# First version of a hand-synchronised, software-pipelined kernel for layernorm, 16-head stablemax attention and a top-2-of-4 expert FFN over 32 batches

A Trainium2 kernel in raw Bass, reviewed for correctness before it was run.

## The reference

~~~python
import numpy as np
import jax
import jax.numpy as jnp
def _softmax(x, axis=-1):
    return jax.nn.softmax(x, axis=axis)
def _gelu(x):
    return jax.nn.gelu(x, approximate=True)
def _silu(x):
    return jax.nn.silu(x)
def _sigmoid(x):
    return jax.nn.sigmoid(x)
def _layernorm(x, axis=-1, eps=1e-05):
    m = jnp.mean(x, axis=axis, keepdims=True)
    v = jnp.var(x, axis=axis, keepdims=True)
    return (x - m) / jnp.sqrt(v + eps)
def _scatter_add(tgt, idx, src, axis=0):
    return tgt.at[idx].add(src)
def _segment_sum(src, seg, n):
    return jax.ops.segment_sum(src, seg, n)
kernel_name = 'mk_seq_preln_d1_jaxref_r8_f59ed2'
def setup_inputs(seed: int=0):
    np.random.seed(seed)
    _w = jnp.asarray
    def _L0_attn_setup():
        import jax, jax.numpy as jnp
        import numpy as np
        NUM_HEADS = 16
        def _stablemax3_s(x):
            pos = 1.0 + x * (1.0 + 0.5 * x * (1.0 + x / 3.0))
            neg = 1.0 / (1.0 - x * (1.0 - 0.5 * x * (1.0 - x / 3.0)))
            return jnp.where(x >= 0, pos, neg)
        def stablemax3(logits, axis=-1):
            logits = logits - jnp.max(logits, axis=axis, keepdims=True)
            s = _stablemax3_s(logits)
            return s / jnp.sum(s, axis=axis, keepdims=True)
        key = jax.random.key(seed)
        k1, k2, k3 = jax.random.split(key, 3)
        B, S, D = (2, 256, 128)
        x = jax.random.normal(k1, (B, S, D), dtype=jnp.float32)
        w_qkv = jax.random.normal(k2, (3 * D, D), dtype=jnp.float32) * 0.02
        w_out = jax.random.normal(k3, (D, D), dtype=jnp.float32) * 0.02
        b_out = jnp.zeros((D,), dtype=jnp.float32)
        return {'x': x, 'w_qkv': w_qkv, 'w_out': w_out, 'b_out': b_out}
    _L0_attn_in = _L0_attn_setup()
    def _L0_ffn_setup():
        import jax, jax.numpy as jnp
        import numpy as np
        B, S, D, F, E, K = (4, 256, 128, 512, 4, 2)
        key = jax.random.key(seed)
        k = jax.random.split(key, 6)
        x = jax.random.normal(k[0], (B, S, D), jnp.float32)
        router_w = jax.random.normal(k[1], (D, E), jnp.float32) * D ** (-0.5)
        router_b = jnp.zeros((E,), jnp.float32)
        w1 = jax.random.normal(k[2], (E, D, F), jnp.float32) * 0.02
        w3 = jax.random.normal(k[3], (E, D, F), jnp.float32) * 0.02
        w2 = jax.random.normal(k[4], (E, F, D), jnp.float32) * 0.02
        return {'x': x, 'router_w': router_w, 'router_b': router_b, 'w1': w1, 'w3': w3, 'w2': w2}
    _L0_ffn_in = _L0_ffn_setup()
    _d = {'L0_attn_x': _L0_attn_in['x'], 'L0_attn_w_qkv': _L0_attn_in['w_qkv'], 'L0_attn_w_out': _L0_attn_in['w_out'], 'L0_attn_b_out': _L0_attn_in['b_out'], 'L0_ffn_router_w': _L0_ffn_in['router_w'], 'L0_ffn_router_b': _L0_ffn_in['router_b'], 'L0_ffn_w1': _L0_ffn_in['w1'], 'L0_ffn_w3': _L0_ffn_in['w3'], 'L0_ffn_w2': _L0_ffn_in['w2']}
    _x0 = _d['L0_attn_x']
    _d['L0_attn_x'] = jax.random.normal(jax.random.fold_in(jax.random.key(seed), 1), (32, 256, 128), dtype=_x0.dtype)
    del _x0
    return _d
def reference(L0_attn_x, L0_attn_w_qkv, L0_attn_w_out, L0_attn_b_out, L0_ffn_router_w, L0_ffn_router_b, L0_ffn_w1, L0_ffn_w3, L0_ffn_w2):
    def _L0_attn_ref(x, w_qkv, w_out, b_out):
        import jax, jax.numpy as jnp
        import numpy as np
        NUM_HEADS = 16
        def _stablemax3_s(x):
            pos = 1.0 + x * (1.0 + 0.5 * x * (1.0 + x / 3.0))
            neg = 1.0 / (1.0 - x * (1.0 - 0.5 * x * (1.0 - x / 3.0)))
            return jnp.where(x >= 0, pos, neg)
        def stablemax3(logits, axis=-1):
            logits = logits - jnp.max(logits, axis=axis, keepdims=True)
            s = _stablemax3_s(logits)
            return s / jnp.sum(s, axis=axis, keepdims=True)
        B, S, D = x.shape
        H = NUM_HEADS
        hd = D // H
        scale = hd ** (-0.5)
        qkv = x @ w_qkv.T
        qkv = qkv.reshape(B, S, 3, H, hd)
        qkv = jnp.transpose(qkv, (2, 0, 3, 1, 4))
        q, k, v = (qkv[0], qkv[1], qkv[2])
        attn = jnp.einsum('bhsd,bhtd->bhst', q, k) * scale
        attn = stablemax3(attn, axis=-1)
        out = jnp.einsum('bhst,bhtd->bhsd', attn, v)
        out = jnp.transpose(out, (0, 2, 1, 3)).reshape(B, S, D)
        return out @ w_out.T + b_out
    def _L0_ffn_ref(x, router_w, router_b, w1, w3, w2):
        import jax, jax.numpy as jnp
        import numpy as np
        B, S, D, F, E, K = (4, 256, 128, 512, 4, 2)
        b, s, d = x.shape
        T = b * s
        e = router_w.shape[1]
        xf = x.reshape(T, d)
        logits = xf @ router_w + router_b
        probs = jax.nn.softmax(logits, axis=-1)
        top_p, top_i = jax.lax.top_k(probs, K)
        top_p = top_p / jnp.sum(top_p, axis=-1, keepdims=True)
        gates = jnp.zeros((T, e), xf.dtype).at[jnp.arange(T)[:, None], top_i].add(top_p)
        h = jax.nn.silu(jnp.einsum('td,edf->etf', xf, w1)) * jnp.einsum('td,edf->etf', xf, w3)
        expert_out = jnp.einsum('etf,efd->etd', h, w2)
        out = jnp.einsum('te,etd->td', gates, expert_out)
        return out.reshape(b, s, d)
    x = L0_attn_x
    x = x + _L0_attn_ref(_layernorm(x, axis=-1), L0_attn_w_qkv, L0_attn_w_out, L0_attn_b_out)
    x = x + _L0_ffn_ref(_layernorm(x, axis=-1), L0_ffn_router_w, L0_ffn_router_b, L0_ffn_w1, L0_ffn_w3, L0_ffn_w2)
    return x
_drawn_inputs = setup_inputs
def setup_inputs(seed=0):
    import zlib
    import numpy as np
    out = dict(_drawn_inputs(seed))
    spreads = {'L0_attn_b_out': (0.0, 0.1), 'L0_ffn_router_b': (0.0, 0.8)}
    factors = {'L0_attn_w_qkv': 8.0,
     'L0_attn_w_out': 8.0,
     'L0_ffn_router_w': 8.0,
     'L0_ffn_w1': 6.373,
     'L0_ffn_w3': 6.343,
     'L0_ffn_w2': 6.352}
    for name, (base, spread) in spreads.items():
        noise = np.random.default_rng([zlib.crc32(name.encode()), seed]).standard_normal(out[name].shape)
        drawn = base * np.exp(spread * noise) if base else spread * noise
        out[name] = jnp.asarray(drawn.astype(out[name].dtype))
    for name, factor in factors.items():
        out[name] = (out[name] * factor).astype(out[name].dtype)
    return out
~~~

## The kernel

A first version; none has passed the check yet.

The kernel runs the whole pre-norm layer on one core as a skewed pipeline. In step n it normalises batch n+2, projects and finds score maxima for n+1, weights values for n, projects attention and routes for n-1, and runs experts for n-2. The stablemax cubic is evaluated as (W²+3)·W+2 with W = max − logit + 1, where the max enters the score matmul through two extra contraction rows. Scores, router and expert up-projections use float32r operands split into high and low parts to keep near-fp32 accuracy. Each engine has a static prologue, a runtime loop over batch pairs and a static epilogue, all ordered by counting semaphores.

~~~python
import concourse.bass as bass
from concourse import mybir
from contextlib import ExitStack
def attention_then_experts_kernel(nc: bass.Bass, x: bass.AP, w_qkv: bass.AP, w_out: bass.AP, b_out: bass.AP,
                                  router_w: bass.AP, router_b: bass.AP, w1: bass.AP, w3: bass.AP, w2: bass.AP,
                                  out: bass.AP):
    F32 = mybir.dt.float32
    F32R = mybir.dt.float32r
    ALU = mybir.AluOpType
    ACT = mybir.ActivationFunctionType
    AX = mybir.AxisListType
    B, S, D = x.shape
    E, _, F = w1.shape
    H = 16
    HD = D // H
    SCALE = float(HD) ** -0.5
    EPS = 1e-5
    C = S // 128
    G = H // 4
    FB = F // 128
    NB = E * FB
    U = G * C
    MROW = 96
    KROWS = MROW + 2
    UP = NB // 2
    scratch = nc.dram_tensor("qk_scratch", [4, 128, S], F32).ap()
    def row_to_all(ap, n):
        return bass.AP(ap.tensor, ap.offset, [[0, 128], [1, n]])
    ctx = ExitStack()
    with ctx:
        def sb(name, shape, dt=F32):
            return ctx.enter_context(nc.sbuf_tensor(name, shape, dt))
        def sem(name):
            return ctx.enter_context(nc.semaphore(name))
        ident = sb("ident", [128, 128])
        proj_T = sb("proj_T", [128, 4, D])
        w1_hi = sb("w1_hi", [128, E, F], F32R)
        w1_lo = sb("w1_lo", [128, E, F], F32R)
        w3_hi = sb("w3_hi", [128, E, F], F32R)
        w3_lo = sb("w3_lo", [128, E, F], F32R)
        w2_sb = sb("w2_sb", [128, NB, D])
        rw_raw = sb("rw_raw", [128, E])
        rw_hi = sb("rw_hi", [128, E], F32R)
        rw_lo = sb("rw_lo", [128, E], F32R)
        b_out_all = sb("b_out_all", [128, D])
        router_b_all = sb("router_b_all", [128, E])
        earlier = sb("earlier", [128, E, E])
        x_in = sb("x_in", [128, C, D])
        xn = sb("xn", [128, C, D])
        xn_T = sb("xn_T", [128, S])
        qk_split = sb("qk_split", [128, 4, S], F32R)
        q_stack = [sb(f"q_stack{i}", [128, H, S], F32R) for i in range(2)]
        k_stack = [sb(f"k_stack{i}", [128, H, S], F32R) for i in range(2)]
        v_pad = [sb(f"v_pad{i}", [128, C, H, 32]) for i in range(2)]
        mx = sb("mx", [128, C, H])
        m_split = sb("m_split", [H, 2, S], F32R)
        w_sq = sb("w_sq", [128, 2, 4 * S])
        poly = sb("poly", [128, U, 4 * S])
        o_T = sb("o_T", [128, G, S])
        den_r = sb("den_r", [128, C, H])
        attn = sb("attn", [128, C, D])
        attn_T = sb("attn_T", [128, S])
        x_res = sb("x_res", [128, C, D])
        x_resb = sb("x_resb", [128, C, D])
        y_acc = [sb(f"y_acc{i}", [128, C, D]) for i in range(2)]
        two = sb("two", [128, 1])
        stats = sb("stats", [128, 2 * C, 6])
        mean_var = sb("mean_var", [128, 2 * C, 2])
        eps_all = sb("eps_all", [128, 2 * C])
        minus_half = sb("minus_half", [128, 2 * C])
        three_halves = sb("three_halves", [128, 2 * C])
        half_var = sb("half_var", [128, 2 * C])
        var_eps = sb("var_eps", [128, 2 * C])
        ln_var = sb("ln_var", [128, 2 * C])
        rstd0 = sb("rstd0", [128, 2 * C])
        newton = sb("newton", [128, 2 * C])
        rstd = sb("rstd", [128, 2 * C])
        xn2 = sb("xn2", [128, C, D])
        xn2_hi = sb("xn2_hi", [128, S], F32R)
        xn2_lo = sb("xn2_lo", [128, S], F32R)
        silu_a = sb("silu_a", [128, 2, 2 * S])
        hid = sb("hid", [128, NB, S])
        logits = sb("logits", [128, C, E])
        top_l = sb("top_l", [128, C])
        shifted = sb("shifted", [128, C, E])
        exp_l = sb("exp_l", [128, C, E])
        above = sb("above", [128, C, E, E])
        equal = sb("equal", [128, C, E, E])
        rank = sb("rank", [128, C, E])
        chosen = sb("chosen", [128, C, E])
        chosen_sum = sb("chosen_sum", [128, C])
        chosen_r = sb("chosen_r", [128, C])
        gates = [sb(f"gates{i}", [128, C, E]) for i in range(2)]
        sc = ctx.enter_context(nc.psum_tensor("sc", [128, 2, 4 * S], F32))
        up_a = ctx.enter_context(nc.psum_tensor("up_a", [128, 2 * S], F32))
        up_b = ctx.enter_context(nc.psum_tensor("up_b", [128, 2 * S], F32))
        pv = ctx.enter_context(nc.psum_tensor("pv", [128, 2, S], F32))
        misc = ctx.enter_context(nc.psum_tensor("misc", [128, 512], F32))
        ld_w = sem("ld_w")
        ident_ok = sem("ident_ok")
        consts_ok = sem("consts_ok")
        consts_v = sem("consts_v")
        q_blank = sem("q_blank")
        k_blank = sem("k_blank")
        split_ok = sem("split_ok")
        wT_full = sem("wT_full")
        proj_ok = sem("proj_ok")
        x_loaded = sem("x_loaded")
        xr_loaded = sem("xr_loaded")
        xres_ok = sem("xres_ok")
        agg_ok = sem("agg_ok")
        var_ok = sem("var_ok")
        lnv_ok = sem("lnv_ok")
        rstd0_ok = sem("rstd0_ok")
        newton_step = sem("newton_step")
        rstd_ok = sem("rstd_ok")
        xn_ok = sem("xn_ok")
        xn2_ok = sem("xn2_ok")
        xnT_full = sem("xnT_full")
        xnT_ok = sem("xnT_ok")
        qk_full = sem("qk_full")
        qk_hi_ok = sem("qk_hi_ok")
        qk_ok = sem("qk_ok")
        v_full = sem("v_full")
        v_ok = sem("v_ok")
        qk_stored = sem("qk_stored")
        stacked = [sem(f"stacked{i}") for i in range(2)]
        s_full = sem("s_full")
        s_used = sem("s_used")
        mT_full = sem("mT_full")
        m_hi_ok = sem("m_hi_ok")
        m_ok = sem("m_ok")
        m_stacked = [sem(f"m_stacked{i}") for i in range(2)]
        w_full = sem("w_full")
        sq_ok = sem("sq_ok")
        poly_ok = sem("poly_ok")
        ln_ok = sem("ln_ok")
        p_ok = sem("p_ok")
        pv_full = sem("pv_full")
        o_ok0 = sem("o_ok0")
        o_ok1 = sem("o_ok1")
        oq_full = sem("oq_full")
        den_ok = sem("den_ok")
        attn_ok = sem("attn_ok")
        attnT_full = sem("attnT_full")
        attnT_ok = sem("attnT_ok")
        res_full = sem("res_full")
        y_ok = sem("y_ok")
        xn2T_full = sem("xn2T_full")
        xn2_hi_ok = sem("xn2_hi_ok")
        xn2_lo_ok = sem("xn2_lo_ok")
        lg_full = sem("lg_full")
        lg_ok = sem("lg_ok")
        shift_ok = sem("shift_ok")
        exp_ok = sem("exp_ok")
        route_step = sem("route_step")
        gates_ok = sem("gates_ok")
        a_full = sem("a_full")
        silu_ok = sem("silu_ok")
        b_full = sem("b_full")
        hid_ok = sem("hid_ok")
        down_full = sem("down_full")
        acc_ok = sem("acc_ok")
        stored = [sem(f"stored{i}") for i in range(2)]
        ROUTE = 6
        def no(i, off):
            return 2 * i + off
        def has(i, off):
            return not isinstance(i, int) or 0 <= no(i, off) < B
        def after(eng, s, count):
            if not isinstance(count, int) or count > 0:
                eng.wait_ge(s, count)
        def pair_count(i, off, each):
            return (i + off // 2 + 1) * each
        def over_batches(eng, half_a, half_b):
            for n in range(-2, 2):
                half_a(n // 2, n % 2)
                half_b(n // 2, n % 2)
            with eng.Fori(1, B // 2 - 1) as i:
                for off in range(2):
                    half_a(i, off)
                    half_b(i, off)
            for n in range(B - 2, B + 2):
                half_a(n // 2, n % 2)
                half_b(n // 2, n % 2)
        block = ctx.enter_context(nc.Block())
        @block.sync
        def _(sp):
            sp.dma_start(poly[:, 4, 0:3 * D].rearrange("p (s d) -> p s d", s=3),
                         w_qkv.rearrange("(s o) d -> o s d", s=3)).then_inc(ld_w, 16)
            sp.dma_start(poly[:, 4, 3 * D:4 * D], w_out).then_inc(ld_w, 16)
            sp.dma_start(b_out_all[:], row_to_all(b_out, D)).then_inc(ld_w, 16)
            sp.dma_start(router_b_all[:], row_to_all(router_b, E)).then_inc(ld_w, 16)
            sp.dma_start(rw_raw[:], router_w).then_inc(ld_w, 16)
            sp.dma_start(poly[:, 0:2, :].rearrange("p a (b f) -> p (a b) f", b=2),
                         w1.rearrange("e d f -> d e f")).then_inc(ld_w, 16)
            sp.dma_start(poly[:, 2:4, :].rearrange("p a (b f) -> p (a b) f", b=2),
                         w3.rearrange("e d f -> d e f")).then_inc(ld_w, 16)
            sp.dma_start(w2_sb[:], w2.rearrange("e (c p) d -> p (e c) d", p=128)).then_inc(ld_w, 16)
            def value(v):
                if not isinstance(v, int):
                    sp.compute_val(v)
                return v
            def address(offset):
                value(offset)
                value(offset * 4)
                return offset
            def batch_at(t, offset):
                return bass.AP(t.tensor, offset, [[D, 128], [128 * D, C], [1, D]])
            def first_half(i, off):
                n = no(i, off)
                par = (off + 1) % 2
                xn_used, x_from, y_from = value(n + 2), address((n + 2) * S * D), address(n * S * D)
                split, scratch_read, w_used = value(n + 2), value(pair_count(i, off, 128)), value(U * n)
                stored_qk, res_used = value(16 * (n + 2)), value(n)
                if has(i, off + 2):
                    after(sp, xn_ok, xn_used)
                    sp.dma_start(x_in[:], batch_at(x, x_from)).then_inc(x_loaded, 16)
                if has(i, off + 1):
                    after(sp, qk_ok, split)
                    after(sp, stacked[1 - par], scratch_read)
                    sp.dma_start(scratch.rearrange("a p t -> p a t"), qk_split[:].bitcast(F32)).then_inc(qk_stored, 16)
                    after(sp, w_full, w_used)
                    sp.wait_ge(qk_stored, stored_qk)
                    if isinstance(i, int) and 0 <= n + 1 < 2:
                        sp.wait_ge(q_blank, n + 2)
                        sp.wait_ge(k_blank, 2 * (n + 2))
                    for stack, parts in ((q_stack, (0, 0, 1, 1)), (k_stack, (2, 3, 2, 3))):
                        for r, part in enumerate(parts):
                            sp.dma_start(stack[par][HD * r:HD * (r + 1), :, :].bitcast(F32),
                                         scratch[part].rearrange("(h d) t -> d h t", d=HD)).then_inc(stacked[par], 16)
                if has(i, off):
                    after(sp, xres_ok, res_used)
                    sp.dma_start(x_res[:], batch_at(x, y_from)).then_inc(xr_loaded, 16)
            def second_half(i, off):
                n = no(i, off)
                m_split_at, added, out_at = value(n + 2), value(E * C * (n - 1)), address((n - 2) * S * D)
                if has(i, off + 1):
                    par = (off + 1) % 2
                    sp.wait_ge(m_ok, m_split_at)
                    for a in range(2):
                        sp.dma_start(q_stack[par][MROW + a:MROW + a + 1, :, :].bitcast(F32),
                                     m_split[:, a, :].bitcast(F32)).then_inc(m_stacked[par], 16)
                if has(i, off - 2):
                    par = off % 2
                    sp.wait_ge(acc_ok, added)
                    sp.dma_start(batch_at(out, out_at), y_acc[par][:]).then_inc(stored[par], 16)
            over_batches(sp, first_half, second_half)
            for par in range(2):
                sp.wait_ge(stored[par], 16 * (B // 2))
        @block.gpsimd
        def _(pool):
            nc.gpsimd.memset(ident[:], 0.0).then_inc(consts_ok, 1)
            nc.gpsimd.memset(earlier[:], 1.0).then_inc(consts_ok, 1)
            nc.gpsimd.memset(eps_all[:], EPS)
            nc.gpsimd.memset(minus_half[:], -0.5)
            nc.gpsimd.memset(three_halves[:], 1.5).then_inc(consts_ok, 1)
            pool.wait_ge(consts_ok, 3)
            nc.gpsimd.affine_select(out=ident[:], in_=ident[:], compare_op=ALU.not_equal, fill=1.0, base=0,
                                    pattern=[[-1, 128]], channel_multiplier=1).then_inc(ident_ok, 1)
            nc.gpsimd.affine_select(out=earlier[:], in_=earlier[:], compare_op=ALU.is_ge, fill=0.0, base=-1,
                                    pattern=[[1, E], [-1, E]], channel_multiplier=0).then_inc(consts_ok, 1)
            pool.wait_ge(consts_ok, 4)
            for par in range(2):
                nc.gpsimd.memset(k_stack[par][0:MROW].bitcast(F32), 0.0).then_inc(k_blank, 1)
                pool.wait_ge(k_blank, 2 * par + 1)
                nc.gpsimd.memset(k_stack[par][MROW:KROWS].bitcast(F32), 1.0).then_inc(k_blank, 1)
                pool.wait_ge(k_blank, 2 * par + 2)
            pool.wait_ge(ld_w, 16 * 8)
            def first_half(i, off):
                if has(i, off):
                    m = no(i, off)
                    pool.wait_ge(xr_loaded, 16 * (m + 1))
                    after(pool, y_ok, C * m)
                    for c in range(C):
                        last = nc.gpsimd.tensor_tensor(x_resb[:, c, :], x_res[:, c, :], b_out_all[:], ALU.add)
                    last.then_inc(xres_ok, 1)
            def second_half(i, off):
                lo, hi = (0 if has(i, off - 1) else C), (2 * C if has(i, off + 2) else C)
                if lo < hi:
                    k = no(i, off) + 2
                    s = slice(lo, hi)
                    pool.wait_ge(agg_ok, k + 1)
                    nc.gpsimd.tensor_tensor(var_eps[:, s], mean_var[:, s, 1], eps_all[:, s], ALU.add).then_inc(var_ok, 1)
                    pool.wait_ge(var_ok, k + 1)
                    nc.gpsimd.tensor_tensor(half_var[:, s], var_eps[:, s], minus_half[:, s],
                                            ALU.mult).then_inc(newton_step, 1)
                    pool.wait_ge(rstd0_ok, k + 1)
                    nc.gpsimd.tensor_tensor(newton[:, s], rstd0[:, s], rstd0[:, s], ALU.mult).then_inc(newton_step, 1)
                    pool.wait_ge(newton_step, 4 * k + 2)
                    nc.gpsimd.tensor_tensor(newton[:, s], newton[:, s], half_var[:, s], ALU.mult).then_inc(newton_step, 1)
                    pool.wait_ge(newton_step, 4 * k + 3)
                    nc.gpsimd.tensor_tensor(newton[:, s], newton[:, s], three_halves[:, s],
                                            ALU.add).then_inc(newton_step, 1)
                    pool.wait_ge(newton_step, 4 * k + 4)
                    nc.gpsimd.tensor_tensor(rstd[:, s], rstd0[:, s], newton[:, s], ALU.mult).then_inc(rstd_ok, 1)
            over_batches(pool, first_half, second_half)
        @block.scalar
        def _(act):
            def first_half(i, off):
                n = no(i, off)
                if has(i, off - 1):
                    act.wait_ge(pv_full, G * n)
                    after(act, oq_full, C * (n - 1))
                    nc.scalar.copy(o_T[:, 2:4, :], pv[:]).then_inc(o_ok1, 1)
                if has(i, off + 1):
                    m = n + 1
                    act.wait_ge(xnT_full, m + 1)
                    after(act, v_full, m)
                    nc.scalar.copy(xn_T[:], misc[:, 0:S]).then_inc(xnT_ok, 1)
                for u in range(U):
                    if has(i, off - 2):
                        k = UP * (n - 2) + u
                        act.wait_ge(a_full, k + 1)
                        after(act, hid_ok, k - 1 if u > 1 else k - u)
                        nc.scalar.activation(silu_a[:, u % 2, :], up_a[:], ACT.Silu).then_inc(silu_ok, 1)
                    if has(i, off):
                        k = U * n + u
                        act.wait_ge(w_full, k + 1)
                        after(act, poly_ok, k - 1 if u > 1 else k - u)
                        nc.scalar.activation(w_sq[:, u % 2, :], sc[:, u % 2, :], ACT.Square).then_inc(sq_ok, 1)
                    if u == 0 and has(i, off + 1):
                        m = n + 1
                        act.wait_ge(qk_full, m + 1)
                        after(act, qk_stored, 16 * m)
                        nc.scalar.copy(qk_split[:, 0, :], misc[:, 0:S])
                        nc.scalar.mul(qk_split[:, 2, :], misc[:, S:2 * S], -SCALE).then_inc(qk_hi_ok, 1)
                    if u == 1 and has(i, off + 1):
                        m, par = n + 1, (off + 1) % 2
                        act.wait_ge(v_full, m + 1)
                        act.wait_ge(consts_v, 4)
                        after(act, pv_full, G * (m - 1))
                        for c in range(C):
                            last = nc.scalar.copy(v_pad[par][:, c, :, 0:HD],
                                                  misc[:, c * D:(c + 1) * D].rearrange("p (h d) -> p h d", d=HD))
                        last.then_inc(v_ok, 1)
                    if u == 5 and has(i, off - 1):
                        m = n - 1
                        act.wait_ge(attnT_full, m + 1)
                        after(act, res_full, m)
                        nc.scalar.copy(attn_T[:], misc[:, 0:S]).then_inc(attnT_ok, 1)
            def second_half(i, off):
                n = no(i, off)
                lo, hi = (0 if has(i, off - 1) else C), (2 * C if has(i, off + 2) else C)
                if lo < hi:
                    k = n + 2
                    s = slice(lo, hi)
                    act.wait_ge(var_ok, k + 1)
                    nc.scalar.activation(ln_var[:, s], var_eps[:, s], ACT.Ln).then_inc(lnv_ok, 1)
                    act.wait_ge(lnv_ok, k + 1)
                    after(act, rstd_ok, k)
                    nc.scalar.activation(rstd0[:, s], ln_var[:, s], ACT.Exp, scale=-0.5).then_inc(rstd0_ok, 1)
                def log_of(g):
                    act.wait_ge(poly_ok, U * n + C * (g + 1))
                    nc.scalar.activation(poly[:, C * g:C * (g + 1), :], poly[:, C * g:C * (g + 1), :], ACT.Ln,
                                         bias=two[:]).then_inc(ln_ok, 1)
                def weights_of(g):
                    act.wait_ge(ln_ok, G * n + g + 1)
                    nc.scalar.activation(poly[:, C * g:C * (g + 1), :], poly[:, C * g:C * (g + 1), :], ACT.Exp,
                                         scale=-1.0).then_inc(p_ok, 1)
                if has(i, off):
                    log_of(0)
                for g in range(G):
                    if has(i, off):
                        if g + 1 < G:
                            log_of(g + 1)
                        weights_of(g)
                    if g == 0 and has(i, off - 1):
                        m = n - 1
                        act.wait_ge(xn2T_full, m + 1)
                        after(act, b_full, UP * m)
                        after(act, lg_full, m)
                        nc.scalar.copy(xn2_hi[:], misc[:, 0:S]).then_inc(xn2_hi_ok, 1)
                    if g == 2 and has(i, off - 1):
                        m = n - 1
                        act.wait_ge(shift_ok, m + 1)
                        nc.scalar.activation(exp_l[:], shifted[:], ACT.Exp).then_inc(exp_ok, 1)
            act.wait_ge(consts_v, 4)
            over_batches(act, first_half, second_half)
        @block.vector
        def _(dve):
            nc.vector.memset(two[:], 2.0).then_inc(consts_v, 1)
            for par in range(2):
                nc.vector.memset(q_stack[par][0:MROW].bitcast(F32), 0.0).then_inc(q_blank, 1)
            for par in range(2):
                nc.vector.memset(v_pad[par][:], 0.0)
            nc.vector.memset(gates[0][:], 0.0).then_inc(consts_v, 1)
            dve.wait_ge(consts_v, 2)
            for par in range(2):
                nc.vector.memset(v_pad[par][:, :, :, HD], 1.0).then_inc(consts_v, 1)
            dve.wait_ge(wT_full, 1)
            nc.vector.tensor_copy(proj_T[:].rearrange("p s d -> p (s d)"), misc[:]).then_inc(proj_ok, 1)
            dve.wait_ge(ld_w, 16 * 8)
            raw1 = poly[:, 0:2, :].rearrange("p a n -> p (a n)")
            raw3 = poly[:, 2:4, :].rearrange("p a n -> p (a n)")
            splits = ((w1_hi[:].rearrange("p e f -> p (e f)"), w1_lo[:].rearrange("p e f -> p (e f)"), raw1),
                      (w3_hi[:].rearrange("p e f -> p (e f)"), w3_lo[:].rearrange("p e f -> p (e f)"), raw3),
                      (rw_hi[:], rw_lo[:], rw_raw[:]))
            for k, (hi, lo, raw) in enumerate(splits):
                nc.vector.tensor_copy(hi, raw).then_inc(split_ok, 1)
                dve.wait_ge(split_ok, 2 * k + 1)
                nc.vector.tensor_tensor(lo, raw, hi.bitcast(F32), ALU.subtract).then_inc(split_ok, 1)
            def first_half(i, off):
                n = no(i, off)
                for u in range(U):
                    if has(i, off):
                        k = U * n + u
                        dve.wait_ge(sq_ok, k + 1)
                        if u % C == 0:
                            after(dve, pv_full, G * (n - 1) + u // C + 1)
                        nc.vector.scalar_tensor_tensor(poly[:, u, :], w_sq[:, u % 2, :], 3.0, sc[:, u % 2, :],
                                                       ALU.add, ALU.mult).then_inc(poly_ok, 1)
                    if has(i, off - 2):
                        k = UP * (n - 2) + u
                        dve.wait_ge(b_full, k + 1)
                        dve.wait_ge(silu_ok, k + 1)
                        if u == 0:
                            after(dve, down_full, E * (n - 2))
                        nc.vector.tensor_tensor(hid[:, 2 * u:2 * u + 2, :].rearrange("p a t -> p (a t)"),
                                                silu_a[:, u % 2, :], up_b[:], ALU.mult).then_inc(hid_ok, 1)
                    if u == 0 and has(i, off + 1):
                        m = n + 1
                        dve.wait_ge(qk_hi_ok, m + 1)
                        nc.vector.tensor_tensor(qk_split[:, 1, :], misc[:, 0:S], qk_split[:, 0, :].bitcast(F32),
                                                ALU.subtract)
                        nc.vector.scalar_tensor_tensor(qk_split[:, 3, :], misc[:, S:2 * S], -SCALE,
                                                       qk_split[:, 2, :].bitcast(F32), ALU.mult,
                                                       ALU.subtract).then_inc(qk_ok, 1)
                    if u in (2, 3) and has(i, off - 1):
                        m, c = n - 1, u - 2
                        by_head = misc[:].rearrange("p (h e) -> p h e", e=32)
                        dve.wait_ge(oq_full, C * m + c + 1)
                        nc.vector.reciprocal(den_r[:, c, :], by_head[:, :, HD]).then_inc(den_ok, 1)
                        dve.wait_ge(den_ok, C * m + c + 1)
                        after(dve, attnT_full, m)
                        nc.vector.tensor_tensor(attn[:, c, :].rearrange("p (h d) -> p h d", d=HD),
                                                by_head[:, :, 0:HD],
                                                den_r[:, c, :].unsqueeze(2).to_broadcast([128, H, HD]),
                                                ALU.mult).then_inc(attn_ok, 1)
                    if u == 6 and has(i, off - 1):
                        m, par = n - 1, (off - 1) % 2
                        dve.wait_ge(res_full, m + 1)
                        dve.wait_ge(xres_ok, m + 1)
                        after(dve, stored[par], pair_count(i, off - 3, 16))
                        for c in range(C):
                            nc.vector.tensor_tensor(y_acc[par][:, c, :], misc[:, c * D:(c + 1) * D],
                                                    x_resb[:, c, :], ALU.add).then_inc(y_ok, 1)
            def second_half(i, off):
                n = no(i, off)
                lo, hi = (0 if has(i, off - 1) else C), (2 * C if has(i, off + 2) else C)
                k = n + 2
                if lo < hi:
                    if has(i, off + 2):
                        dve.wait_ge(x_loaded, 16 * (n + 3))
                    if has(i, off - 1):
                        dve.wait_ge(y_ok, C * n)
                    after(dve, rstd_ok, k)
                    for s in range(lo, hi):
                        src = y_acc[(off - 1) % 2][:, s, :] if s < C else x_in[:, s - C, :]
                        nc.vector.bn_stats(stats[:, s, :], src)
                    nc.vector.drain()
                    for s in range(lo, hi):
                        last = nc.vector.bn_aggr(mean_var[:, s, :], stats[:, s, :])
                    last.then_inc(agg_ok, 1)
                def scores_max(u):
                    g, c = u // C, u % C
                    dve.wait_ge(s_full, U * (n + 1) + u + 1)
                    if u == 0:
                        after(dve, mT_full, n + 1)
                    nc.vector.tensor_reduce(mx[:, c, 4 * g:4 * g + 4],
                                            sc[:, u % 2, :].rearrange("p (j t) -> p j t", j=4), AX.X, ALU.min,
                                            negate=True).then_inc(s_used, 1)
                def normalise():
                    dve.wait_ge(rstd_ok, k + 1)
                    for s in range(lo, hi):
                        if s == 0:
                            after(dve, xn2T_full, n - 1)
                        if s == C:
                            after(dve, xnT_full, n + 2)
                        dst, src = ((xn2[:, s, :], y_acc[(off - 1) % 2][:, s, :]) if s < C
                                    else (xn[:, s - C, :], x_in[:, s - C, :]))
                        ins = nc.vector.tensor_scalar(dst, src, mean_var[:, s, 0:1], rstd[:, s:s + 1], ALU.subtract,
                                                      ALU.mult)
                        if s == C - 1:
                            ins.then_inc(xn2_ok, 1)
                        if s == 2 * C - 1:
                            ins.then_inc(xn_ok, 1)
                def add_expert(e):
                    m, par = n - 2, off % 2
                    dve.wait_ge(down_full, E * m + e + 1)
                    bank = (up_a, up_b)[e % 2]
                    for c in range(C):
                        after(dve, acc_ok, E * C * m + C * e - (C - 1) + c if e else 0)
                        nc.vector.scalar_tensor_tensor(y_acc[par][:, c, :], bank[:, c * D:(c + 1) * D],
                                                       gates[par][:, c, e:e + 1], y_acc[par][:, c, :], ALU.mult,
                                                       ALU.add).then_inc(acc_ok, 1)
                def route_logits():
                    m = n - 1
                    dve.wait_ge(lg_full, m + 1)
                    for c in range(C):
                        last = nc.vector.tensor_tensor(logits[:, c, :], misc[:, c * E:(c + 1) * E], router_b_all[:],
                                                       ALU.add)
                    last.then_inc(lg_ok, 1)
                    dve.wait_ge(lg_ok, m + 1)
                    nc.vector.tensor_reduce(top_l[:], logits[:], AX.X, ALU.max).then_inc(route_step, 1)
                    dve.wait_ge(route_step, ROUTE * m + 1)
                    after(dve, exp_ok, m)
                    nc.vector.tensor_tensor(shifted[:], logits[:], top_l[:].unsqueeze(2).to_broadcast([128, C, E]),
                                            ALU.subtract).then_inc(shift_ok, 1)
                    for c in range(C):
                        l_j = logits[:, c, :].unsqueeze(1).to_broadcast([128, E, E])
                        l_i = logits[:, c, :].unsqueeze(2).to_broadcast([128, E, E])
                        nc.vector.tensor_tensor(above[:, c], l_j, l_i, ALU.is_gt)
                        last = nc.vector.tensor_tensor(equal[:, c], l_j, l_i, ALU.is_equal)
                    last.then_inc(route_step, 1)
                    dve.wait_ge(route_step, ROUTE * m + 2)
                    for c in range(C):
                        last = nc.vector.tensor_tensor(equal[:, c], equal[:, c], earlier[:], ALU.mult)
                    last.then_inc(route_step, 1)
                    dve.wait_ge(route_step, ROUTE * m + 3)
                    nc.vector.tensor_tensor(above[:].rearrange("p c i j -> p (c i j)"),
                                            above[:].rearrange("p c i j -> p (c i j)"),
                                            equal[:].rearrange("p c i j -> p (c i j)"), ALU.add).then_inc(route_step, 1)
                    dve.wait_ge(route_step, ROUTE * m + 4)
                    nc.vector.tensor_reduce(rank[:], above[:], AX.X, ALU.add).then_inc(route_step, 1)
                def route_gates():
                    m, par = n - 1, (off - 1) % 2
                    dve.wait_ge(route_step, ROUTE * m + 5)
                    dve.wait_ge(exp_ok, m + 1)
                    nc.vector.scalar_tensor_tensor(chosen[:], rank[:], 1.5, exp_l[:], ALU.is_lt,
                                                   ALU.mult).then_inc(gates_ok, 1)
                    dve.wait_ge(gates_ok, 3 * m + 1)
                    nc.vector.tensor_reduce(chosen_sum[:], chosen[:], AX.X, ALU.add).then_inc(gates_ok, 1)
                    dve.wait_ge(gates_ok, 3 * m + 2)
                    nc.vector.reciprocal(chosen_r[:], chosen_sum[:]).then_inc(gates_ok, 1)
                    dve.wait_ge(gates_ok, 3 * m + 3)
                    nc.vector.tensor_tensor(gates[par][:], chosen[:],
                                            chosen_r[:].unsqueeze(2).to_broadcast([128, C, E]),
                                            ALU.mult).then_inc(route_step, 1)
                for u in range(U):
                    if has(i, off + 1):
                        scores_max(u)
                    if u == 1 and lo < hi:
                        normalise()
                    if u % 2 == 1 and u < U - 1 and has(i, off - 2):
                        if u == 1:
                            after(dve, route_step, ROUTE * (n - 1))
                        add_expert(u // 2)
                    if u == 4 and has(i, off - 1):
                        m = n - 1
                        dve.wait_ge(xn2_hi_ok, m + 1)
                        nc.vector.tensor_tensor(xn2_lo[:], misc[:, 0:S], xn2_hi[:].bitcast(F32),
                                                ALU.subtract).then_inc(xn2_lo_ok, 1)
                if has(i, off - 1):
                    route_logits()
                if has(i, off + 1):
                    m = n + 1
                    dve.wait_ge(mT_full, m + 1)
                    after(dve, m_stacked[off % 2], pair_count(i, off, 32))
                    nc.vector.tensor_scalar(m_split[:, 0, :], misc[0:H, 0:S], 1.0, None, ALU.add).then_inc(m_hi_ok, 1)
                    dve.wait_ge(m_hi_ok, m + 1)
                    nc.vector.scalar_tensor_tensor(m_split[:, 1, :], misc[0:H, 0:S], 1.0,
                                                   m_split[:, 0, :].bitcast(F32), ALU.add,
                                                   ALU.subtract).then_inc(m_ok, 1)
                if has(i, off):
                    dve.wait_ge(pv_full, G * n + 2)
                    after(dve, oq_full, C * n)
                    nc.vector.tensor_copy(o_T[:, 0:2, :], pv[:]).then_inc(o_ok0, 1)
                if has(i, off - 2):
                    add_expert(E - 1)
                if has(i, off - 1):
                    route_gates()
            dve.wait_ge(consts_ok, 4)
            over_batches(dve, first_half, second_half)
        @block.tensor
        def _(pe):
            pe.wait_ge(ident_ok, 1)
            pe.wait_ge(ld_w, 16 * 8)
            for s in range(4):
                last = nc.tensor.transpose(misc[:, s * D:(s + 1) * D], poly[:, 4, s * D:(s + 1) * D], ident[:])
            last.then_inc(wT_full, 1)
            pe.wait_ge(proj_ok, 1)
            pe.wait_ge(split_ok, 6)
            pe.wait_ge(k_blank, 4)
            pe.wait_ge(q_blank, 2)
            def exact(dst, lhs, rhs):
                terms = ((0, 0), (0, 1), (1, 0))
                for k, (a, b) in enumerate(terms):
                    last = nc.tensor.matmul(dst, lhs[a], rhs[b], start=(k == 0), stop=(k == len(terms) - 1))
                return last
            def first_half(i, off):
                n = no(i, off)
                if has(i, off + 1):
                    m = n + 1
                    pe.wait_ge(xn_ok, m + 1)
                    after(pe, m_ok, m)
                    for c in range(C):
                        last = nc.tensor.transpose(misc[:, c * 128:(c + 1) * 128], xn[:, c, :], ident[:])
                    last.then_inc(xnT_full, 1)
                for u in range(U):
                    if has(i, off - 2):
                        m = n - 2
                        k = UP * m + u
                        after(pe, silu_ok, k)
                        if u == 0:
                            after(pe, acc_ok, E * C * m)
                            pe.wait_ge(xn2_lo_ok, m + 1)
                        for half in range(2):
                            e, f = divmod(2 * u + half, FB)
                            fs = slice(f * 128, (f + 1) * 128)
                            last = exact(up_a[:, half * S:(half + 1) * S], (w1_hi[:, e, fs], w1_lo[:, e, fs]),
                                         (xn2_hi[:], xn2_lo[:]))
                        last.then_inc(a_full, 1)
                    if has(i, off):
                        par = off % 2
                        k = U * n + u
                        g, c = u // C, u % C
                        if u < 2:
                            pe.wait_ge(s_used, U * (n + 1) - 1 + u)
                        else:
                            pe.wait_ge(poly_ok, k - 1)
                        if u == 0:
                            pe.wait_ge(m_stacked[par], pair_count(i, off, 32))
                        for j in range(4):
                            last = nc.tensor.matmul(sc[:, u % 2, j * S:(j + 1) * S],
                                                    k_stack[par][0:KROWS, 4 * g + j, c * 128:(c + 1) * 128],
                                                    q_stack[par][0:KROWS, 4 * g + j, :], start=True, stop=True)
                        last.then_inc(w_full, 1)
                    if has(i, off - 2):
                        m = n - 2
                        k = UP * m + u
                        after(pe, hid_ok, k)
                        for half in range(2):
                            e, f = divmod(2 * u + half, FB)
                            fs = slice(f * 128, (f + 1) * 128)
                            last = exact(up_b[:, half * S:(half + 1) * S], (w3_hi[:, e, fs], w3_lo[:, e, fs]),
                                         (xn2_hi[:], xn2_lo[:]))
                        last.then_inc(b_full, 1)
                    if u == 0 and has(i, off + 1):
                        m = n + 1
                        pe.wait_ge(xnT_ok, m + 1)
                        nc.tensor.matmul(misc[:, 0:S], proj_T[:, 0, :], xn_T[:], start=True, stop=True)
                        nc.tensor.matmul(misc[:, S:2 * S], proj_T[:, 1, :], xn_T[:], start=True,
                                         stop=True).then_inc(qk_full, 1)
                    if u == 1 and has(i, off + 1):
                        m = n + 1
                        pe.wait_ge(qk_ok, m + 1)
                        for c in range(C):
                            last = nc.tensor.matmul(misc[:, c * D:(c + 1) * D], xn_T[:, c * 128:(c + 1) * 128],
                                                    proj_T[:, 2, :], start=True, stop=True)
                        last.then_inc(v_full, 1)
                    if u in (2, 3) and has(i, off - 1):
                        m, c = n - 1, u - 2
                        if c == 0:
                            pe.wait_ge(o_ok1, m + 1)
                            pe.wait_ge(o_ok0, m + 1)
                            if has(i, off + 1):
                                pe.wait_ge(v_ok, n + 2)
                            else:
                                pe.wait_ge(lg_ok, m)
                        else:
                            pe.wait_ge(attn_ok, C * m + c)
                        for g in range(G):
                            last = nc.tensor.transpose(misc[:, g * 128:(g + 1) * 128],
                                                       o_T[:, g, c * 128:(c + 1) * 128], ident[:])
                        last.then_inc(oq_full, 1)
                    if u == 4 and has(i, off - 1):
                        m = n - 1
                        pe.wait_ge(attn_ok, C * (m + 1))
                        for c in range(C):
                            last = nc.tensor.transpose(misc[:, c * 128:(c + 1) * 128], attn[:, c, :], ident[:])
                        last.then_inc(attnT_full, 1)
                    if u == 5 and has(i, off - 1):
                        m = n - 1
                        pe.wait_ge(attnT_ok, m + 1)
                        for c in range(C):
                            last = nc.tensor.matmul(misc[:, c * D:(c + 1) * D], attn_T[:, c * 128:(c + 1) * 128],
                                                    proj_T[:, 3, :], start=True, stop=True)
                        last.then_inc(res_full, 1)
            def second_half(i, off):
                n = no(i, off)
                def scores(u):
                    m, par = n + 1, (off + 1) % 2
                    g, c = u // C, u % C
                    if u < 2:
                        after(pe, poly_ok, U * m - 1 + u)
                        if u == 0:
                            pe.wait_ge(stacked[par], pair_count(i, off + 1, 128))
                    else:
                        pe.wait_ge(s_used, U * m + u - 1)
                    for j in range(4):
                        last = nc.tensor.matmul(sc[:, u % 2, j * S:(j + 1) * S],
                                                q_stack[par][0:MROW, 4 * g + j, c * 128:(c + 1) * 128],
                                                k_stack[par][0:MROW, 4 * g + j, :], start=True, stop=True)
                    last.then_inc(s_full, 1)
                def down(e):
                    m = n - 2
                    bank = (up_a, up_b)[e % 2]
                    if e == 0:
                        pe.wait_ge(hid_ok, UP * (m + 1))
                    if e >= 2:
                        pe.wait_ge(acc_ok, E * C * m + C * (e - 1))
                    for c in range(C):
                        for f in range(FB):
                            last = nc.tensor.matmul(bank[:, c * D:(c + 1) * D], hid[:, FB * e + f, c * 128:(c + 1) * 128],
                                                    w2_sb[:, FB * e + f, :], start=(f == 0), stop=(f == FB - 1))
                    last.then_inc(down_full, 1)
                def weighted_values(g):
                    par = off % 2
                    pe.wait_ge(p_ok, G * n + g + 1)
                    if g == 0:
                        pe.wait_ge(v_ok, n + 1)
                        after(pe, o_ok1, n)
                    if g == 2:
                        pe.wait_ge(o_ok0, n + 1)
                    for c in range(C):
                        for j in range(4):
                            last = nc.tensor.matmul(pv[32 * j:32 * j + 32, g % 2, :], v_pad[par][:, c, 4 * g + j, :],
                                                    poly[:, C * g + c, j * S:(j + 1) * S], start=(c == 0),
                                                    stop=(c == C - 1))
                    last.then_inc(pv_full, 1)
                for u in range(U):
                    if has(i, off + 1):
                        scores(u)
                    if u % 2 == 0 and has(i, off - 2):
                        down(u // 2)
                    if u == 2 and has(i, off - 1):
                        m = n - 1
                        pe.wait_ge(xn2_ok, m + 1)
                        pe.wait_ge(y_ok, C * (m + 1))
                        for c in range(C):
                            last = nc.tensor.transpose(misc[:, c * 128:(c + 1) * 128], xn2[:, c, :], ident[:])
                        last.then_inc(xn2T_full, 1)
                    if u in (3, 5) and has(i, off):
                        weighted_values(u // 2 - 1)
                if has(i, off - 1):
                    m = n - 1
                    pe.wait_ge(xn2_lo_ok, m + 1)
                    for c in range(C):
                        cs = slice(c * 128, (c + 1) * 128)
                        last = exact(misc[:, c * E:(c + 1) * E], (xn2_hi[:, cs], xn2_lo[:, cs]), (rw_hi[:], rw_lo[:]))
                    last.then_inc(lg_full, 1)
                if has(i, off + 1):
                    m = n + 1
                    pe.wait_ge(s_used, U * (m + 1))
                    if has(i, off - 1):
                        pe.wait_ge(lg_ok, n)
                    elif has(i, off + 1):
                        pe.wait_ge(v_ok, m + 1)
                    for c in range(C):
                        last = nc.tensor.transpose(misc[0:H, c * 128:(c + 1) * 128], mx[:, c, :], ident[:])
                    last.then_inc(mT_full, 1)
                if has(i, off):
                    weighted_values(2)
                    weighted_values(3)
            over_batches(pe, first_half, second_half)
_INS = ['L0_attn_x', 'L0_attn_w_qkv', 'L0_attn_w_out', 'L0_attn_b_out', 'L0_ffn_router_w', 'L0_ffn_router_b',
        'L0_ffn_w1', 'L0_ffn_w3', 'L0_ffn_w2']
_OUTS = [((32, 256, 128), 'float32')]
def kernel(**inputs):
    import numpy as _np
    import concourse.bacc as _bacc
    from concourse import mybir as _mybir
    from concourse.bass_utils import run_bass_kernel_spmd as _run
    nc = _bacc.Bacc("TRN2", target_bir_lowering=False, num_devices=1)
    arrays, args = {}, []
    for name in _INS:
        a = _np.ascontiguousarray(inputs[name])
        arrays[f"in_{name}_dram"] = a
        args.append(nc.dram_tensor(f"in_{name}_dram", a.shape, _mybir.dt.from_np(a.dtype), kind="ExternalInput").ap())
    for i, (shape, dtype) in enumerate(_OUTS):
        dt = _mybir.dt.from_np(_np.dtype(dtype))
        args.append(nc.dram_tensor(f"out_{i}_dram", shape, dt, kind="ExternalOutput").ap())
    attention_then_experts_kernel(nc, *args)
    r = _run(nc, [arrays], core_ids=[0])
    got = tuple(r.results[0][f"out_{i}_dram"] for i in range(len(_OUTS)))
    return got[0]
~~~

## The check

The check is the build for the chip, then a run in the instruction-level simulator with its race detector on. The run must end, and the outputs must be finite and agree with the reference within bounds. The ways it can end:

A. it passes
B. a data race: two accesses to the same memory (SBUF, PSUM or DRAM) that nothing orders, a PSUM bank conflict among them
C. a semaphore race: a wait that different increments can meet, or an increment or clear that is not ordered with a wait and can change what the wait sees
D. deadlock or hang: instructions wait on each other for ever, whether the build finds the cycle, the simulator stops, or the run times out
E. NaN or inf turns up in an output or on the way
F. wrong values: finite, but they differ from the reference by more than the check allows
G. a read of memory that was never written or still holds another tile's data, or an access out of bounds
H. the build refuses the kernel: no space, an operand or instruction that the hardware rules do not allow, or a check of the builder such as low-precision accumulation
I. the chip stops the program with an error

## The review, before the run

**Trip structure.** `over_batches` runs n = −2..1 statically, i = 1..14 (n = 2..29) in `Fori`, then n = 30..33. Inside the loop n+2 ≤ 31 and n−2 ≥ 0, so `has` returning true for a symbolic i is right. No runtime wait count is negative; the smallest is `pair_count(1, -3, 16)` = 0.

**misc, the busiest bank.**
- Order per step: xn transposes, q/k, v, two o transposes, attn transpose, out projection, xn2 transposes, router logits, max transpose.
- Each PE write waits on the last reader: `m_ok`, `xnT_ok`, `qk_ok`, `v_ok`, `attn_ok`, `attnT_ok`, `y_ok`, `xn2_lo_ok`, `lg_ok`.
- The weak spot is n = 31. No xn transpose waits on `m_ok`, and the o transpose waits only on `lg_ok >= 30`. PE has by then passed `m_stacked[1] >= 512`, which SP's DMAs raise only after `m_ok >= 32`. It is ordered.
- At n = 32, `lg_ok >= 31` is batch 30, the last user.

**sc.** The weighting pass waits for `s_used >= 8(n+1)-1+u` and then `poly_ok >= k-1`. The max pass waits for `poly_ok >= 8m-1+u` and then `s_used >= 8m+u-1`. Each is exactly the previous use of that two-bank slot. In the weighting pass DVE reads sc only after `sq_ok`, so ACT and DVE do not meet in a bank there.

**pv, up_a, up_b.** Group 2 waits on `o_ok0` and the next batch's group 0 on `o_ok1`. The four pv groups open together lie in different quadrants, which the PSUM page of the Trainium skill treats as independent. `down` waits for all of `hid_ok`, which implies Silu is done. The next batch waits for `acc_ok >= 8m`.

**DMA buffers.**
- Scratch is rewritten only after `stacked[1-par]` shows batch n's eight loads (128 per batch).
- The stacks are rewritten after `w_full >= 8n`.
- `m_split` waits on the previous `m_stacked`; y_acc waits on `stored` for batch n−3. Both `pair_count` parities check out.
- DMA semaphores are waited on only at full totals, with earlier DMAs already drained.

**Same-engine read-after-write.** den_r, ln_var, the Newton chain, the routing chain, m hi/lo and successive `acc_ok` all have waits. bn_stats to bn_aggr relies on `nc.vector.drain()` alone.

**Deadlock.** The second half is the tight part. PE's xn2 transpose needs `normalise` after `scores_max(1)`, and scores 0–2 need only `scores_max(0)`. ACT's router exp needs `shift_ok`, which needs PE past `weighted_values(1)`. That needs only `p_ok` 4n+2, which ACT issues earlier. No cycle.

**Uninitialised reads.** Stack rows 32–95 are zeroed and k rows 96–97 set to 1. q rows 96–97 are read only after `m_stacked`. v_pad is zeroed with column 8 set to one, so every row of pv is defined.

**Maths.** W³+3W+2 = 6(1+w+w²/2+w³/6), and the 6 cancels in the normalisation. `negate=True` on the min of the negated logits gives the maximum. Tie ranking matches top_k. Gate normalisation cancels the softmax denominator. The dropped lo·lo term in `exact` is negligible.

**Space.** SBUF is about 203,000 bytes per partition against roughly 212,992 usable. PSUM is 4+1+1+1+1 = 8 banks.

**Build rules.** Engine accesses start at partition 0 or 96. The pv outputs start at 0, 32, 64 and 96. DVE never takes two PSUM inputs. DMAs bitcast float32r to fp32, so the HWDGE no-cast rule on the DMA page of the Trainium skill holds.

**Least trusted place.** The float32r stacks are filled by fp32-bitcast DMAs and memsets. The max rows go through a DMA from [16, 256] to [1, 16, 256]. Element counts agree and the values were already rounded when qk_split and m_split were written, but a builder check could object to either. Next is the lone drain.

Chances: A 0.60, B 0.09, C 0.02, D 0.05, E 0.02, F 0.06, G 0.03, H 0.12, I 0.01.

Forecast: A

## The result

The version passed the check.

## Why

The pass agrees with a count of the code. No earlier try and no run with a part left out is shown, so each "slip" below is reasoned and not run.

**misc, one bank for ten uses.** Each new PE write waits for the previous use's last reader.
- The thinnest point is n = 31, where no xn transpose runs and so `after(pe, m_ok, m)` is not issued. At the o transpose there, `pe.wait_ge(lg_ok, m)` with m = 30 stands in for the wait on `v_ok`, and it does not cover batch 31's max transpose.
- The cover comes from the same half. At u = 0 PE waits `m_stacked[par]` for pair_count(15, 1, 32) = 512, and SP issues those DMAs only after `sp.wait_ge(m_ok, m_split_at)` with 32.
- A second cover is `pe.wait_ge(o_ok0, m + 1)` just before the o transposes: DVE raises that count from the o_T copy, which it issues after both m_split reads.

**sc, two slots shared by two passes.**
- In the weighting pass, u = 0 waits for s_used ≥ 8(n+1) − 1, the count of max pass u = 6, the last user of slot 0. From u = 2 it waits for poly_ok ≥ k − 1, the count of step u − 2.
- Square also reads the slot, but `dve.wait_ge(sq_ok, k + 1)` puts it before poly_ok.
- A count one lower in the max pass's wait on s_used would let PE write a slot still being read. The weighting pass's wait on s_used is already covered by `pe.wait_ge(s_used, U * (m + 1))` before the previous step's max transpose.

**poly, written by DVE, rewritten in place twice by ACT, read by PE.**
- DVE reuses a group only after `after(dve, pv_full, G * (n - 1) + u // C + 1)`, the count of that group in batch n − 1.
- Ln waits for both chunks of its group through poly_ok, Exp waits for `ln_ok`, and PE waits for `p_ok`.
- At n = 0 poly still holds raw weights. DVE finished its own splits earlier, and the transposes of `poly[:, 4, ...]` ended before `wT_full`.

**Accumulation groups.** A first matmul clears the written-bits of its bank and quadrants.
- In `exact` and `down`, each group ends before the next group in its bank starts. The four groups open together in pv sit in different quadrants.
- Putting f outside c in `down` would let the second column group's `start` clear the bits of the first, and partial sums would be lost.

**Stacks.** Data fills rows 0–31; rows 32–95 are zeroed; k rows 96–97 hold 1.
- q rows 96–97 are read only by the weighting pass, after `m_stacked`. The max pass stops at `0:MROW`. Using KROWS there would read rows not yet written for that batch.
- `v_pad` is 32 wide, so the matmul writes every pv row that the copies read. A width of 9, with pv outputs of 9 rows, would have left rows that are read but never written.

**Numerics.** Four stacked products give q·k with high and low parts. With W = w + 1, (W² + 3)W + 2 equals 6(1 + w + w²/2 + w³/6), and the 6 cancels.

**Deadlock.** ACT's router Exp stands after `weights_of(2)`, and so after `weights_of(1)`. PE's logits need no more than p_ok ≥ 4n + 2, which `weights_of(1)` supplies, so the wait on `shift_ok` can be met.

**Not settled.** The margin on the numbers is not shown. Nor does one pass show whether `nc.vector.drain()` alone carries bn_stats to bn_aggr on a chip.

## On a chip

The pass does not settle float32r rounding or the accuracy of the Ln and Exp tables on silicon; the skill page "ScalarE: Activation LUTs" gives exp a budget of 400 ULP, and nothing shown says what the simulator uses. The bn_stats to bn_aggr hand-over rests on an explicit drain, which the PSUM page describes as waiting until the engine is idle, but no chip run of this kernel is shown.

## The review in hindsight

The forecast of A was right. The deciding step was following misc into the epilogue: the review saw that at n = 31 the usual `m_ok` wait is absent, that `lg_ok >= 30` does not replace it, and then found the cover in "PE has by then passed `m_stacked[1] >= 512`". Its "waits only on `lg_ok >= 30`" was too narrow, since PE waits there for `o_ok0 >= 31` too, which DVE raises after its m_split reads. A reader who checked only the steady-state trips would have missed that the wait on misc changes there.

The sc counts and the order of ACT's router Exp against `weighted_values(1)` were also worked to the point of closing.

There is one real gap. The reuse of poly across batches, which passes through DVE, ACT, ACT and PE, is never mentioned, and neither is the reuse of w_sq, silu_a, hid or o_T. The wait on `pv_full` in DVE's `first_half` guards that reuse directly, and it deserved a line. The order of accumulation groups within up_a, up_b and misc was not examined either, only the quadrants of pv. Both places hold, so the gap cost nothing here.

The places named as least trusted, the fp32-bitcast DMAs and the [16, 256] to [1, 16, 256] move, were accepted by the build.

## What to carry to other kernels

In a hand-synchronised pipeline, recheck each shared bank in the prologue and epilogue, where a stage that normally carries the wait is skipped, and find which other wait covers the gap. For each reused slot, work out the semaphore value of its previous last reader and compare it with the wait, including buffers rewritten in place by several engines. In each PSUM bank, check that an accumulation group ends before the next `start` in the same quadrant, because the PSUM page says that start clears the bits of the whole bank there and raises no error.
